# A change to a kernel

A Trainium2 kernel in raw Bass. Each change is traced through the code before it is run; then its result is given, and at the end why.

## The inputs

From the reference program:

~~~python
kernel_name = 'mk_cond_seq_d4_seqx_r4_331e31'
~~~

The reference program's inputs, by name, type and shape:

~~~text
x: float32 [16, 256, 256]
cond_1024: float32 [16, 256]
mask_BxS_bk0: bool [16, 256]
L0_cond_W_mod: float32 [256, 1536]
L0_cond_b_mod: float32 [1536]
L0_cond_W_qkv: float32 [256, 3072]
L0_cond_W_out: float32 [1024, 256]
L0_cond_b_out: float32 [256]
L0_cond_W1: float32 [256, 1024]
L0_cond_b1: float32 [1024]
L0_cond_W2: float32 [1024, 256]
L0_cond_b2: float32 [256]
L1_cond_norm1_w: float32 [256]
L1_cond_film1_w: float32 [256, 512]
L1_cond_film1_b: float32 [512]
L1_cond_q_w: float32 [256, 256]
L1_cond_q_b: float32 [256]
L1_cond_k_w: float32 [256, 256]
L1_cond_k_b: float32 [256]
L1_cond_v_w: float32 [256, 256]
L1_cond_v_b: float32 [256]
L1_cond_proj_w: float32 [256, 256]
L1_cond_proj_b: float32 [256]
L1_cond_norm2_w: float32 [256]
L1_cond_film2_w: float32 [256, 512]
L1_cond_film2_b: float32 [512]
L1_cond_mlp_w1: float32 [256, 1024]
L1_cond_mlp_b1: float32 [1024]
L1_cond_mlp_w2: float32 [1024, 256]
L1_cond_mlp_b2: float32 [256]
L2_cond_qkv_w: float32 [256, 768]
L2_cond_proj_w: float32 [256, 256]
L2_cond_proj_b: float32 [256]
L2_cond_fc1_w: float32 [256, 1024]
L2_cond_fc1_b: float32 [1024]
L2_cond_fc2_w: float32 [1024, 256]
L2_cond_fc2_b: float32 [256]
L2_cond_ada1_w: float32 [256, 256]
L2_cond_ada1_b: float32 [256]
L2_cond_ada2_w: float32 [256, 1536]
L2_cond_ada2_b: float32 [1536]
L3_cond_W_ada: float32 [256, 256]
L3_cond_b_ada: float32 [256]
L3_cond_ln1_g: float32 [256]
L3_cond_ln1_b: float32 [256]
L3_cond_Wqkv: float32 [3072, 256]
L3_cond_qn_g: float32 [64]
L3_cond_qn_b: float32 [64]
L3_cond_kn_g: float32 [64]
L3_cond_kn_b: float32 [64]
L3_cond_Wout: float32 [256, 1024]
L3_cond_mlp_g: float32 [256]
L3_cond_mlp_b: float32 [256]
L3_cond_Wgate: float32 [8, 256]
L3_cond_fc1s: float32 [8, 1024, 256]
L3_cond_b1s: float32 [8, 1024]
L3_cond_fc2s: float32 [8, 256, 1024]
L3_cond_b2s: float32 [8, 256]
~~~

## The kernel

This version passes the check below. Parts that the changes do not touch are left out, as marked.

~~~python
import math
from contextlib import ExitStack, contextmanager
import numpy as np
import concourse.bass as bass
from concourse import mybir
F32 = mybir.dt.float32
F32R = mybir.dt.float32r
U8 = mybir.dt.uint8
U32 = mybir.dt.uint32
I32 = mybir.dt.int32
ALU = mybir.AluOpType
ACT = mybir.ActivationFunctionType
AX = mybir.AxisListType
P = 128
B, N, D = 16, 256, 256
TT = N // P
# ... lines 17 to 42 left out
def semaphores(nc, g, prefix):
    ctx, made = ExitStack(), []
    def sem(name):
        made.append(ctx.enter_context(nc.semaphore(f"{prefix}_{name}")))
        return made[-1]
# ... lines 48 to 53 left out
def conditioning(nc, t, g):
    with semaphores(nc, g, "c") as sem, ExitStack() as ctx:
        sb = lambda n, s, d=F32: ctx.enter_context(nc.sbuf_tensor(f"c_{n}", s, d))
        pb = lambda n: ctx.enter_context(nc.psum_tensor(f"c_{n}_ps", [P, 512], F32))
# ... lines 58 to 62 left out
        rows_b, raw = sb("rows", [B, NROW]), sb("raw", [B, 1536])
# ... lines 64 to 199 left out
        at, raw = slice(1024 * k, 1024 * k + 1024), stage[:, k % slots, :]
        pieces.append((t[nm + "_w1"][k * P:(k + 1) * P, :], raw, raw, home[0][:, at], home[1][:, at]))
    for n in range(2):
        at, raw = slice(1024 * n, 1024 * n + 1024), stage[:, (KD + n) % slots, :]
# ... lines 204 to 269 left out
        tiles = self.g["x"][:, bass.ds(i * n, n), :]
        nc.vector.tensor_tensor(tiles, y[:, 0:n, :], tiles, ALU.add).then_inc(s["done"], 1)
def head256(nc, t, g, nm):
    with semaphores(nc, g, nm) as sem, ExitStack() as ctx:
        sb = lambda n, s, d=F32: ctx.enter_context(nc.sbuf_tensor(f"{nm}_{n}", s, d))
        pb = lambda n: ctx.enter_context(nc.psum_tensor(f"{nm}_{n}_ps", [P, 512], F32))
        qk_ps, v_ps, s_ps = [pb("qk0"), pb("qk1")], pb("v"), [pb("s0"), pb("s1")]
# ... lines 277 to 285 left out
        sq, ve, rstd = sb("sq", [P, TT]), sb("ve", [P, TT]), sb("rstd", [P, TT])
# ... lines 287 to 291 left out
        mx, nmx, total, share = sb("mx", [P, TT]), sb("nmx", [P, TT]), sb("total", [P, TT]), sb("share", [P, TT])
        prob, prob_t = sb("prob", [P, TT, N]), sb("prob_t", [P, TT, N])
        o = [sb(f"o{j}", [P, KD, N], F32R) for j in range(2)]
        scale = D ** -0.5
# ... lines 296 to 300 left out
        stats_done, aggr_done, sq_done, ve_done, rstd_done, xn_done, x_biased = (
            sem(n) for n in ("stats", "aggr", "sq", "ve", "rstd", "xn", "x_biased"))
        tp_done, xm_done, xhi_done, xlo_done = sem("tp"), sem("xm"), sem("xhi"), sem("xlo")
        qk_done, qkhi_done, qklo_done, v_done, v_taken = sem("qk"), sem("qkhi"), sem("qklo"), sem("v_done"), sem("v_taken")
        s_done, mx_done, nmx_done, p_done, share_done = sem("s_done"), sem("mx_done"), sem("nmx_done"), sem("p"), sem("share_done")
# ... lines 306 to 320 left out
            def gated_wait(s, val):
                pool.wait_ge(s, val)
                pool.sem_inc(passed, 1)
# ... lines 324 to 341 left out
        def _(act):
            A = nc.scalar.activation
# ... lines 344 to 348 left out
            def qk_hi(j, c):
# ... lines 350 to 391 left out
        def _(pe):
# ... lines 393 to 429 left out
            def scores(j, first):
                pe.wait_ge(qklo_done, KD * j + KD)
                if not first:
                    pe.wait_ge(p_done, TT * j)
                for qt in range(TT):
                    for c in range(KD):
                        last = three(s_ps[qt][:, 0:N], [x[:, c, qt * P:(qt + 1) * P] for x in q],
                                     [x[:, c, :] for x in k_], c == 0, c == KD - 1)
                    last.then_inc(s_done, 1)
# ... lines 439 to 500 left out
        def _(dve):
# ... lines 502 to 594 left out
            for c in range(KD):
                b = COL_AT["L1_cond_v_b"] + c
                V.tensor_scalar(v_diag[:, c, :], g["ident"][:], cols[:, b:b + 1], None, ALU.mult).then_inc(diag_done, 1)
            modulate(0, True)
            x_low(0)
            for n in range(4):
                dve.wait_ge(whi_done, n + 1)
                V.tensor_tensor(w_lo[:, n, :], raw[:, n, :], w_hi[:, n, :].bitcast(F32), ALU.subtract).then_inc(wlo_done, 1)
# ... lines 603 to 621 left out
def heads64_ahead(nc, t, g, sem):
    g["ahead"] = ExitStack()
    sb = lambda n, s, d=F32: g["ahead"].enter_context(nc.sbuf_tensor(n, s, d))
# ... lines 625 to 629 left out
    for half in range(2):
# ... lines 631 to 639 left out
    def scalar_share(act, m):
        if m:
            act.wait_ge(centred, m)
            nc.scalar.activation(pieces[m - 1][2], pieces[m - 1][1], ACT.Copy).then_inc(w_hi, 1)
        if m == MC:
            act.wait_ge(w_hi, MC)
    def vector_share(dve, m):
        V = nc.vector
        if m < MC:
            src = pieces[m][1]
            heads = src.rearrange("p (h d) -> p h d", d=64)
            dve.wait_ge(landed[m], 16)
            V.tensor_reduce(means[:, m, :], heads, AX.X, ALU.add).then_inc(summed, 1)
            dve.wait_ge(summed, m + 1)
            V.scalar_tensor_tensor(heads, means[:, m, :].unsqueeze(2).to_broadcast([P, 8, 64]), -1.0 / 64, heads,
                                   ALU.mult, ALU.add).then_inc(centred, 1)
        if m:
            dve.wait_ge(w_hi, m)
            V.tensor_tensor(pieces[m - 1][3], pieces[m - 1][1], pieces[m - 1][2].bitcast(F32), ALU.subtract).then_inc(w_lo, 1)
# ... lines 659 to 662 left out
def heads64(nc, t, g, nm):
    qknorm, gated = nm == "L3a", nm == "L0a"
    U, VP, PAIRS, EPS = 8, 4, 4, 1e-5
    cols = g["cols"]
    col = lambda n: cols[:, COL_AT[n]:COL_AT[n] + 1]
    with semaphores(nc, g, nm) as sem, ExitStack() as ctx:
        sb = lambda n, s, d=F32: ctx.enter_context(nc.sbuf_tensor(f"{nm}_{n}", s, d))
        pb = lambda n: ctx.enter_context(nc.psum_tensor(f"{nm}_{n}", [P, 512], F32))
        st_ps = [[pb(f"st{j}{h}") for h in range(2)] for j in range(2)]
        s_ps = [pb("s0"), pb("s1")]
        o_ps, sum_ps = pb("o"), pb("sum")
        turns = st_ps[0] + st_ps[1]
        v_bank = lambda n: ((turns[3], turns[1]) if qknorm else (turns[0], turns[1]))[n] if n < 2 else ((sum_ps, o_ps) if qknorm else (o_ps, sum_ps))[n - 2]
        qk_bank = lambda c: turns[(c if c < 6 else 2 * c - 5) % 4 if qknorm else c % 4]
        scale_bank = lambda u: turns[(2, 0, 2, 0, 2, 3, 0, 1)[u]]
        if qknorm:
            wq, wk = g["h64"]
            wv, wo = home_chunks(g["home"], 0), home_rows(g["home"], 2)
        else:
# ... lines 682 to 688 left out
        qk_hi, qk_lo = sb("qk_hi", [P, U, 512], F32R), sb("qk_lo", [P, U, 512], F32R)
        v = sb("v", [P, TT, 1024])
        mx, shift = sb("mx", [P, 2, 2, TT]), sb("shift", [P, 4, 2, TT, 64], F32R)
        prob = sb("prob", [P, 4, 2, 512])
# ... lines 693 to 695 left out
        o_hi, o_lo, o32 = sb("o_hi", [P, 2, 512], F32R), sb("o_lo", [P, 2, 512], F32R), sb("o32", [P, 2, 512])
        xm, xn = prob[:, 2, 0, :].rearrange("p (k n) -> p k n", n=N), prob[:, 2, 1, :].rearrange("p (t d) -> p t d", d=D)
        if qknorm:
            raw = g["raw"]
            o_raw = raw[:, PAIRS:U, :]
            sq = prob[:, 0:2, :, :].rearrange("p s h n -> p (s h) n")
# ... lines 702 to 708 stand in the diff
            gate, y = sb("gate", [P, 2, D]), sb("y", [P, TT, D])
            weights = home_weights(nc, t, g, "L0m", sb("w_stage", [P, 2, 1024])[:])
        landed, v_landed, o_landed = ([sem(f"{x}{n}") for n in range(size)] for x, size in (("landed", 8), ("vland", 2), ("oland", 2)))
        hi_done, lo_done, pre, made, spread_in, spread_done = (sem(x) for x in (
            "hi_done", "lo_done", "pre", "made", "spread_in", "spread_done"))
        wv_hi, wv_done, wo_hi, wo_done, rows_made = (sem(x) for x in ("wv_hi", "wv_done", "wo_hi", "wo_done", "rows_made"))
        stats_done, aggr_done, ve_done, rstd_done, xn_done = (sem(x) for x in ("stats", "aggr", "ve", "rstd", "xn"))
        ln_done, xm_done, xhi_done, xlo_done = sem("ln"), sem("xm"), sem("xhi"), sem("xlo")
        qk_done, qkhi_done, qklo_done, vps_done, v_done = (sem(x) for x in ("qk", "qkhi", "qklo", "vps", "v"))
        s_done, mx_done, shift_done, half_done, st_done, p_done = (sem(x) for x in ("s", "mx", "shift", "half", "st", "p"))
        pv_done, sums_done, o_done = sem("pv"), sem("sums"), sem("o")
        rsum_done, rsum_hi_done, both_done, halves_done = sem("rsum"), sem("rsum_hi"), sem("both"), sem("halves")
        over_done, on_done, ohi_done, olo_done = sem("over"), sem("on"), sem("ohi"), sem("olo")
        out_done, taken, gate_in, xh_done, ep_done = (sem(x) for x in ("out", "taken", "gate_in", "xh", "ep"))
        passed, passed_dve = sem("passed"), sem("passed_dve")
        if qknorm:
# ... lines 725 to 731 stand in the diff
                for k in range(KD):
                    at = slice(512 * half, 512 * half + 512)
# ... lines 734 to 743 stand in the diff
                sp.dma_start(dst, src).then_inc(landed[n], 16)
            for k in range(KD):
                sp.dma_start(v_stage[k], t[nm + "_wv"][k * P:(k + 1) * P, :]).then_inc(v_landed[k], 16)
            if gated:
# ... lines 748 to 751 left out
            heads = t["spread_" + nm][0:2 * U, :]
            by_sum = heads.rearrange("(r q) n -> q r n", q=4)
            for q in range(4):
                for low in range(2):
# ... lines 756 to 766 stand in the diff
                else:
                    sp.wait_ge(wv_done, 2)
                sp.dma_start(o_stage.rearrange("p (c n) -> p c n", n=D),
                             t[nm + "_wo"][4 * n * P:4 * (n + 1) * P, :].rearrange("(c p) n -> p c n", p=P)).then_inc(o_landed[n], 16)
            if gated:
# ... lines 772 to 783 left out
            if qknorm:
                sp.wait_ge(qklo_done, U * B)
# ... lines 786 to 789 left out
        def _(pool):
            def gated_wait(s, val):
                pool.wait_ge(s, val)
                pool.sem_inc(passed, 1)
# ... lines 794 to 810 left out
            for k in range(KD):
                gated_wait(wv_hi, k + 1)
                nc.gpsimd.tensor_tensor(wv[1][:, k, :], v_stage[k], wv[0][:, k, :].bitcast(F32), ALU.subtract).then_inc(wv_done, 1)
            def output_weights():
                for n in range(2):
                    src, cs = o_stage.rearrange("p (c n) -> p c n", n=D), slice(4 * n, 4 * n + 4)
                    gated_wait(o_landed[n], 16)
                    nc.gpsimd.tensor_copy(wo[0][:, cs, :], src).then_inc(wo_hi, 1)
                    gated_wait(wo_hi, n + 1)
                    nc.gpsimd.tensor_tensor(wo[1][:, cs, :], src, wo[0][:, cs, :].bitcast(F32), ALU.subtract).then_inc(wo_done, 1)
# ... lines 821 to 828 stand in the diff
                    nc.gpsimd.tensor_tensor(shift[:, u % 4, :, :, :], neg64[:].unsqueeze(1).unsqueeze(1).to_broadcast([P, 2, TT, 64]),
                                            mx[:, u % 2, :, :].unsqueeze(3).to_broadcast([P, 2, TT, 64]), ALU.mult).then_inc(shift_done, 1)
                def body(i):
# ... lines 832 to 834 left out
                    shift_of(i, 6)
                    shift_of(i, 7)
# ... lines 837 to 844 stand in the diff
                body(B - 1)
            else:
                def body(i):
                    for p in range(3):
# ... lines 849 to 856 stand in the diff
                body(B - 1)
        @block.scalar
        def _(act):
            A = nc.scalar.activation
            def x_hi(i):
                act.wait_ge(xm_done, i + 1)
                A(xt[0][:], xm, ACT.Copy).then_inc(xhi_done, 1)
            def row_high(j):
                act.wait_ge(rsum_done, j + 1)
                A(rsum_hi[:], rsum[:], ACT.Identity, scale=sign[:]).then_inc(rsum_hi_done, 1)
            def o_high(j, n):
# ... lines 868 to 870 left out
                A(o_hi[:, n % 2, :], o32[:, n % 2, :], ACT.Copy).then_inc(ohi_done, 1)
            def body(i, first, final):
                def qk_high(c):
                    act.wait_ge(qk_done, U * i + c + 1)
                    A(qk_hi[:, c, :], qk_bank(c)[:], ACT.Copy).then_inc(qkhi_done, 1)
                def raw_copy(c):
                    act.wait_ge(qk_done, U * i + c + 1)
                    if c >= PAIRS and not first:
# ... lines 879 to 891 stand in the diff
                        act.wait_ge(wv_done, 2)
                    A(lnv, sum_ps[:], ACT.Ln, bias=eps_col[:], scale=1.0 / 64).then_inc(lnv_done, 1)
# ... lines 894 to 900 stand in the diff
                    A(qk_hi[:, u, N:2 * N], raw[:, u, N:2 * N], ACT.Identity, bias=col("kn_b2")).then_inc(qkhi_done, 1)
                def v_copy(n):
                    tt, c0 = n % 2, 512 * (n // 2)
                    act.wait_ge(vps_done, VP * i + n + 1)
                    A(v[:, tt, c0:c0 + 512], v_bank(n)[:], ACT.Copy).then_inc(v_done, 1)
                def exp(u, h):
                    act.wait_ge(st_done, 2 * (U * i + u) + h + 1)
                    A(prob[:, u % 4, h, :], st_ps[u % 2][h][:], ACT.Exp, scale=64 ** -0.5).then_inc(p_done, 1)
                def output(p):
                    act.wait_ge(pv_done, PAIRS * i + p + 1)
                    if qknorm:
                        act.wait_ge(qklo_done, U * i + PAIRS + p + 1)
                    A(o_raw[:, p, :], o_ps[:], ACT.Copy).then_inc(o_done, 1)
                for c in range(U):
                    if c == 1 and not first:
                        row_high(i - 1)
                    if qknorm and c >= 3 and c < 7 and not first:
                        o_high(i - 1, c - 3)
                    if not qknorm and c >= 4 and not first:
                        o_high(i - 1, c - 4)
                    if qknorm:
# ... lines 922 to 928 left out
                if qknorm:
# ... lines 930 to 937 left out
                    v_copy(0)
                    v_copy(1)
# ... lines 940 to 955 stand in the diff
                        if not final:
                            x_hi(i + 1)
                        if qknorm:
                            qn_high(6)
                            qn_high(7)
                    if gated and final:
                        for n in {0: (0,), 1: (1,), 3: (2, 3)}.get(p, ()):
                            weights[1](act, n)
# ... lines 964 to 970 stand in the diff
            for k in range(KD):
                act.wait_ge(v_landed[k], 16)
                A(wv[0][:, k, :], v_stage[k], ACT.Copy).then_inc(wv_hi, 1)
            act.wait_ge(spread_in, SPREADS)
            ins = A(spread[:], spread32, ACT.Copy)
            if qknorm:
                ins = A(spread_q[:], spread_q32, ACT.Copy)
# ... lines 978 to 988 left out
        def _(pe):
            mm = nc.tensor.matmul
            def three(out, lhs, rhs, start, stop):
                mm(out, lhs[0], rhs[0], start=start, stop=False, skip_group_check=True)
                mm(out, lhs[1], rhs[0], start=False, stop=False, skip_group_check=True)
                return mm(out, lhs[0], rhs[1], start=False, stop=stop, skip_group_check=True)
            def transposes(j):
                pe.wait_ge(xn_done, j + 1)
                for k in range(KD):
                    for tt in range(TT):
                        last = nc.tensor.transpose(sum_ps[:, k * N + tt * P:k * N + (tt + 1) * P],
                                                   xn[:, tt, k * P:(k + 1) * P], g["ident"][:])
                last.then_inc(ln_done, 1)
            def over(j, n):
                bank = s_ps[n % 2]
# ... lines 1004 to 1021 left out
            rows = lambda h: slice(64 * h, 64 * h + 64)
            def body(i, first, final):
                def qk(c, j=i):
                    if gated and first and c == 4:
                        pe.wait_ge(lo_done, 8)
                    if c >= 4:
                        pe.wait_ge(sq_done if qknorm else qklo_done, U * j + ((1, 2, 4, 6)[c - 4] if qknorm else c - 3))
                    for part, w in ((0, wq), (1, wk)):
                        for k in range(KD):
                            last = three(qk_bank(c)[:, part * N:(part + 1) * N],
                                         [w[j][:, k, c * P:(c + 1) * P] for j in range(2)],
# ... lines 1033 to 1050 stand in the diff
                    if n < 2:
                        pe.wait_ge(sq_done if qknorm else qklo_done, U * i + n + (7 if qknorm else 5))
                    elif n == 2 and qknorm:
                        pe.wait_ge(lnv_done, 2 * i + 2)
                    elif n == (3 if qknorm else 2):
                        if not first:
                            pe.wait_ge(taken, i)
                    elif not final:
# ... lines 1059 to 1063 left out
                def qk_scale(u):
                    if first and u == 0:
                        pe.wait_ge(spread_done, 1)
                    if u in (0, 4):
                        pe.wait_ge(rqlo_done, 2 * i + 1 + u // 4)
                    if u == 0:
                        pe.wait_ge(sq_done, U * i + 3)
                    elif u == 1:
                        pe.wait_ge(sq_done, U * i + 5)
                    elif u in (5, 7):
                        pe.wait_ge(v_done, VP * i + (u - 3) // 2)
                    else:
                        pe.wait_ge(qn_done, U * i + {2: 1, 3: 2, 4: 3, 6: 4}[u])
                    mm(scale_bank(u)[:], spread_q[:, u * P:(u + 1) * P], rq[u // 4], start=True, stop=True).then_inc(scale_done, 1)
                def scores(u):
                    if qknorm:
                        pe.wait_ge(qkhi_done, U * i + u + 1)
                    if u:
                        pe.wait_ge(mx_done, 2 * (U * i + u))
                    elif not first:
                        pe.wait_ge(on_done, PAIRS * i)
                    for qt in range(TT):
                        for h in range(2):
                            last = mm(s_ps[h][:, qt * N:(qt + 1) * N], qk_hi[rows(h), u, qt * P:(qt + 1) * P],
                                      qk_hi[rows(h), u, N:2 * N], start=True, stop=True, skip_group_check=True)
                            if qt == TT - 1:
                                last.then_inc(s_done, 1)
                def scores_t(u):
                    if u >= 2:
                        pe.wait_ge(p_done, 2 * (U * i + u) - 2)
                    elif qknorm:
                        pe.wait_ge(qn_done, U * (i + 1))
                    else:
                        pe.wait_ge(v_done, VP * i + 2)
                    if qknorm:
                        pe.wait_ge(qklo_done, U * i + u + 1)
                    for kt in range(TT):
# ... lines 1101 to 1108 stand in the diff
                    return mm(out, g["ones_r"][rows(r), :], diag, start=False, stop=(r != h), skip_group_check=True)
                def row_part(p):
                    if p + 1 < PAIRS:
                        scores(2 * p + 2)
                    scores_t(2 * p)
                    scores_t(2 * p + 1)
# ... lines 1115 to 1126 stand in the diff
                            subtract(u, h, 1 - h).then_inc(st_done, 1)
                def column_part(p):
                    if p == 0:
                        pe.wait_ge(v_done, VP * (i + 1))
                    else:
                        pe.wait_ge(o_done, PAIRS * i + p)
                    for u in (2 * p, 2 * p + 1):
                        pe.wait_ge(p_done, 2 * (U * i + u) + 2)
                        for kt in range(TT):
                            for h in range(2):
                                hd = 2 * u + h
                                last = mm(o_ps[rows(h), (u % 2) * N:(u % 2 + 1) * N], v[:, kt, hd * 64:(hd + 1) * 64],
                                          prob[:, u % 4, h, kt * N:(kt + 1) * N], start=(kt == 0), stop=(kt == TT - 1),
                                          skip_group_check=True)
                    last.then_inc(pv_done, 1)
                def sums(p, halved):
                    if halved:
                        pe.wait_ge(halves_done, 3 * i + p + 1)
                    else:
                        pe.wait_ge(p_done, 2 * (U * i + 2 * p) + 4)
                    for kt in range(1 if halved else TT):
                        for odd in range(2):
# ... lines 1149 to 1155 stand in the diff
                def last_over(n):
                    if not first:
# ... lines 1158 to 1169 left out
                if qknorm:
# ... lines 1171 to 1174 left out
                    last_over(1)
                    next_norm()
# ... lines 1177 to 1183 stand in the diff
                    qk(6)
                    qk_scale(0)
                    last_project(1)
# ... lines 1187 to 1197 stand in the diff
                    values(1)
                    scores(1)
# ... lines 1200 to 1203 left out
                else:
# ... lines 1205 to 1214 left out
                        pe.wait_ge(wv_done, 2)
                    values(0)
                    last_project(1)
                    scores(0)
                    values(1)
                    last_project(2)
                    scores(1)
                    last_project(3)
                row_part(0)
                if not qknorm:
                    values(2)
# ... lines 1226 to 1231 stand in the diff
                    pe.wait_ge(p_done, 2 * (U * i + 6) + 1)
                    qk(0, i + 1)
                sums(3, False)
                column_part(3)
                sums(2, True)
# ... lines 1237 to 1239 left out
            if gated:
# ... lines 1241 to 1243 left out
            pe.wait_ge(wo_done, 2)
# ... lines 1245 to 1254 left out
        def _(dve):
# ... lines 1256 to 1267 left out
            def normalise(j):
                dve.wait_ge(rstd_done, j + 1)
                for tt in range(TT):
                    ins = V.tensor_scalar(xn[:, tt, :], tile(j * TT + tt), mv[:, tt, 0:1], rstd[:, tt:tt + 1],
                                          ALU.subtract, ALU.mult)
                ins.then_inc(xn_done, 1)
            def modulate(j):
                dve.wait_ge(ln_done, j + 1)
                at = MOD_AT[nm]
                for k in range(KD):
                    ins = V.tensor_scalar(xm[:, k, :], sum_ps[:, k * N:(k + 1) * N], column(at + k, j),
                                          column(at + 2 + k, j), ALU.mult, ALU.add)
                ins.then_inc(xm_done, 1)
            def x_low(j):
                dve.wait_ge(xhi_done, j + 1)
                V.tensor_tensor(xt[1][:], xm, xt[0][:].bitcast(F32), ALU.subtract).then_inc(xlo_done, 1)
            def reciprocals(j):
                dve.wait_ge(sums_done, j + 1)
                V.reciprocal(rsum[:], sum_ps[:, 0:N]).then_inc(rsum_done, 1)
# ... lines 1287 to 1289 left out
            def over(j, n):
# ... lines 1291 to 1295 left out
                V.tensor_tensor(o32[:, n % 2, :], o_raw[:, n, :], s_ps[n % 2][:], ALU.mult).then_inc(on_done, 1)
            def o_low(j, n):
                dve.wait_ge(ohi_done, PAIRS * j + n + 1)
                V.tensor_tensor(o_lo[:, n % 2, :], o32[:, n % 2, :], o_hi[:, n % 2, :].bitcast(F32), ALU.subtract).then_inc(olo_done, 1)
            def take(j):
# ... lines 1301 to 1303 left out
                if gated:
# ... lines 1305 to 1313 left out
            def body(i, first, final):
                def qk_low(c):
                    dve.wait_ge(qkhi_done, U * i + c + 1)
                    V.tensor_tensor(qk_lo[:, c, :], qk_bank(c)[:], qk_hi[:, c, :].bitcast(F32), ALU.subtract).then_inc(qklo_done, 1)
                def qk_scaled(u):
                    dve.wait_ge(scale_done, U * i + u + 1)
                    V.tensor_tensor(raw[:, u, :], raw[:, u, :], scale_bank(u)[:], ALU.mult).then_inc(qn_done, 1)
                def qn_low(u):
                    dve.wait_ge(qkhi_done, U * i + u + 1)
                    for part, name in ((0, "qn_b2"), (1, "kn_b2")):
                        at = slice(part * N, part * N + N)
                        ins = V.scalar_tensor_tensor(qk_lo[:, u, at], raw[:, u, at], col(name), qk_hi[:, u, at].bitcast(F32),
                                                     ALU.add, ALU.subtract)
                    ins.then_inc(qklo_done, 1)
                def maxes(u):
                    if u >= 2 or not first:
                        dve.wait_ge(shift_done, U * i + u - 1)
                    for h in range(2):
                        dve.wait_ge(s_done, 2 * (U * i + u) + h + 1)
                        V.tensor_reduce(mx[:, u % 2, h, :], s_ps[h][:].rearrange("p (t n) -> p t n", t=TT), AX.X, ALU.max).then_inc(mx_done, 1)
                    if not qknorm:
                        dve.wait_ge(mx_done, 2 * (U * i + u) + 2)
                        V.tensor_tensor(shift[:, u % 4, :, :, :], neg64[:].unsqueeze(1).unsqueeze(1).to_broadcast([P, 2, TT, 64]),
# ... lines 1337 to 1343 stand in the diff
                def last_o_low(n):
                    if not first:
# ... lines 1346 to 1350 left out
                if not qknorm:
# ... lines 1352 to 1356 left out
                if qknorm:
# ... lines 1358 to 1374 left out
                    maxes(0)
                    rq_low(1)
                    maxes(1)
                    for u in range(4, U):
                        qk_scaled(u)
                else:
# ... lines 1381 to 1391 left out
                    last_o_low(1)
                    qk_low(6)
                    last_over(3)
                    last_o_low(2)
                    qk_low(7)
                    last_o_low(3)
                    maxes(0)
                    maxes(1)
                for p in range(PAIRS):
                    if p + 1 < PAIRS:
                        maxes(2 * p + 2)
                    if p == 1 and not final:
# ... lines 1404 to 1406 left out
                    if qknorm and p < 3:
                        qn_low(2 * p + 2)
                    if p + 1 < PAIRS:
                        maxes(2 * p + 3)
                    if qknorm and p < 3:
                        qn_low(2 * p + 3)
                    if p == 1 and gated and not first:
                        add(i - 1)
                    if gated and final:
                        for n in {1: (0,), 2: (1,), 3: (2, 3)}.get(p, ()):
                            weights[2](dve, n)
            if qknorm:
                V.memset(eps_col[:], EPS).then_inc(consts, 1)
# ... lines 1420 to 1425 stand in the diff
            x_low(0)
            def remainder(n):
                dve.wait_ge(hi_done, n + 1)
                V.tensor_tensor(pieces[n][3], pieces[n][1], pieces[n][2].bitcast(F32), ALU.subtract).then_inc(lo_done, 1)
# ... lines 1430 to 1433 left out
            dve.wait_ge(wo_done, 2)
# ... lines 1435 to 1443 left out
            if gated:
                add(B - 1)
def heads16_ahead(nc, t, g, sem):
    nm, U = "L2a", 4
    g["ahead"] = ExitStack()
    sb = lambda n, s, d=F32: g["ahead"].enter_context(nc.sbuf_tensor(n, s, d))
# ... lines 1450 to 1458 left out
    v, mx = sb("L2a_v", [P, TT, 16, 32]), sb("L2a_mx", [P, 2, TT, P], F32R)
# ... lines 1460 to 1480 left out
        for at in (0, 64):
# ... lines 1482 to 1501 left out
        for n, (row, c) in enumerate(((0, 17), (64, 17), (32, 0))):
# ... lines 1503 to 1505 left out
        G.tensor_copy(sum_sel[:, 0:4], g["ident"][:].rearrange("p (h d) -> p h d", d=32)[:, :, 16]).then_inc(made, 1)
        G.tensor_copy(sum_sel[:, 4:32], g["ident"][:, 16:17].to_broadcast([P, 28])).then_inc(made, 1)
        pool.wait_ge(made, 18)
    def scalar_share(act, m):
        A = nc.scalar.activation
# ... lines 1511 to 1521 left out
        V = nc.vector
# ... lines 1523 to 1534 left out
def heads16(nc, t, g):
    nm, U, PIECES, EPS, VW = "L2a", 4, 2, 1e-5, 512
    with semaphores(nc, g, nm) as sem, ExitStack() as ctx:
        sb = lambda n, s, d=F32: ctx.enter_context(nc.sbuf_tensor(f"{nm}_{n}", s, d))
        pb = lambda n: ctx.enter_context(nc.psum_tensor(f"{nm}_{n}", [P, 512], F32))
        st_ps = [[pb(f"st{j}{h}") for h in range(2)] for j in range(2)]
        s_ps = [pb("s0"), pb("s1")]
# ... lines 1542 to 1544 left out
        wq, wk, wv, wo, spread, sum_sel, aug_sel, aug, neg_r, masks, v, mx, y_bias = g["h16"]
# ... lines 1546 to 1548 left out
        qk_hi, qk_lo = sb("qk_hi", [P, U, 512], F32R), sb("qk_lo", [P, U, 512], F32R)
        prob = sb("prob", [P, 4, 512])
        o_raw, o32 = sb("o_raw", [P, PIECES, 512]), sb("o32", [P, PIECES, 512])
# ... lines 1552 to 1557 left out
        qk_done, qkhi_done, qklo_done, vps_done, v_done = (sem(x) for x in ("qk", "qkhi", "qklo", "vps", "v"))
        s_done, mx_done, mxt_done, shift_done, st_done, p_done = (sem(x) for x in ("s", "mx", "mxt", "shift", "st", "p"))
# ... lines 1560 to 1585 left out
            def gated_wait(s, val):
                pool.wait_ge(s, val)
                pool.sem_inc(passed, 1)
# ... lines 1589 to 1628 left out
        def _(act):
            A = nc.scalar.activation
# ... lines 1631 to 1677 left out
        def _(pe):
# ... lines 1679 to 1712 left out
            rows = lambda w, h: slice(64 * (w % 2) + 32 * h, 64 * (w % 2) + 32 * h + 32)
# ... lines 1714 to 1719 left out
            def scores(pair, w):
                c = w // 2 % U
                for qt in range(TT):
                    for h in range(2):
                        last = mm(s_ps[h][:, qt * N:(qt + 1) * N], qk_hi[rows(w, h), c, qt * P:(qt + 1) * P],
                                  qk_hi[rows(w, h), c, N:2 * N], start=True, stop=True)
                        if qt == TT - 1:
                            last.then_inc(s_done, 1)
# ... lines 1728 to 1731 left out
            def body(i, first, final):
                def scores_t(w):
                    for kt in range(TT):
                        ks = slice(N + kt * P, N + (kt + 1) * P)
# ... lines 1736 to 1833 left out
        def _(dve):
# ... lines 1835 to 1869 left out
            def maxes(pair, w):
                for h in range(2):
                    dve.wait_ge(s_done, 2 * pair + h + 1)
                    at = 64 * (w % 2) + 32 * h
                    V.tensor_reduce(mx[:, w // 2 % 2, :, at], s_ps[h][:].rearrange("p (t n) -> p t n", t=TT), AX.X, ALU.max).then_inc(mx_done, 1)
# ... lines 1875 to 1930 left out
def mlp(nc, t, g, nm, norm, eps, ahead=None):
    gated = nm != "L1m"
    late = nm == "L2m"
    with semaphores(nc, g, nm) as sem, ExitStack() as ctx:
        sb = lambda n, s, d=F32: ctx.enter_context(nc.sbuf_tensor(f"{nm}_{n}", s, d))
        pb = lambda n: ctx.enter_context(nc.psum_tensor(f"{nm}_{n}", [P, 512], F32))
# ... lines 1937 to 1980 left out
            def gated_wait(s, val):
                pool.wait_ge(s, val)
                pool.sem_inc(passed, 1)
# ... lines 1984 to 2165 left out
def route(nc, t, g, out, moe):
    with semaphores(nc, g, "r") as sem, ExitStack() as ctx:
        sb = lambda n, s, d=F32: ctx.enter_context(nc.sbuf_tensor(f"r_{n}", s, d))
        pb = lambda n: ctx.enter_context(nc.psum_tensor(f"r_{n}", [P, 512], F32))
# ... lines 2170 to 2177 left out
        same, same_b = sb("same", [P, E]), sb("same_b", [P, HALF, E], BF16)
# ... lines 2179 to 2209 left out
        def _(sp):
# ... lines 2211 to 2214 left out
            rows = t["token_rows"].rearrange("(t p) r -> p t r", p=P)
# ... lines 2216 to 2229 left out
                nc.gpsimd.tensor_copy(shifts[0:LOW, j, LOW * j:LOW * (j + 1)], g["ident"][0:LOW, 0:LOW]).then_inc(shifts_made, 1)
# ... lines 2231 to 2294 left out
                    last = nc.tensor.transpose(back_ps[h][:, tt * P:(tt + 1) * P], lgs[:, h, tt * P:(tt + 1) * P], g["ident"][:])
# ... lines 2296 to 2314 left out
            nc.tensor.transpose(thr_ps[:, 0:P], thr_wide[:].bitcast(F32), g["ident"][:]).then_inc(thr_done, 1)
# ... lines 2316 to 2352 left out
            step(V.tensor_reduce(same[:], g["ident"][:].rearrange("p (t e) -> p e t", e=E), AX.X, ALU.add))
# ... lines 2354 to 2471 left out
def experts(nc, t, g, out, moe):
    nm = "moe"
    with semaphores(nc, g, nm) as sem, ExitStack() as ctx:
        sb = lambda n, s, d=F32: ctx.enter_context(nc.sbuf_tensor(f"{nm}_{n}", s, d))
        pb = lambda n: ctx.enter_context(nc.psum_tensor(f"{nm}_{n}", [P, 512], F32))
# ... lines 2477 to 2514 left out
            def gated_wait(s, val):
                pool.wait_ge(s, val)
                pool.sem_inc(passed, 1)
# ... lines 2518 to 2622 left out
                    last = nc.tensor.transpose(tp_ps[k][:, s * P:(s + 1) * P], xn[:, s, k * P:(k + 1) * P], g["ident"][:])
# ... lines 2624 to 2630 left out
        def _(dve):
# ... lines 2632 to 2658 left out
            def low(e, hi_done, dst, src, done):
# ... lines 2660 to 2723 left out
        sb = lambda n, s, d=F32: ctx.enter_context(nc.sbuf_tensor(n, s, d))
        sem = lambda n: ctx.enter_context(nc.semaphore(n))
        g = {"x": sb("x_sb", [P, TILES, D]), "cols": sb("cols_sb", [P, NCOL]), "mod": sb("mod_sb", [P, NMOD, B + 2]),
             "ident": sb("ident_sb", [P, P]), "ones": sb("ones", [P, P]), "ones_r": sb("ones_r", [P, P], F32R),
# ... lines 2728 to 2732 left out
        g.update(home=[sb(f"home{j}", [P, 2048], F32R) for j in range(4)], home_in=[sem(f"home_in{n}") for n in range(4)],
                 home_hi=sem("home_hi"), home_lo=sem("home_lo"))
# ... lines 2735 to 2821 left out
    for n, heads, width in (("L0a", 16, 64), ("L1a", 1, 256), ("L2a", 16, 32), ("L3a", 16, 64)):
# ... lines 2823 to 2826 left out
def kernel(**inputs):
# ... lines 2828 to 2834 left out
    t["token_rows"] = nc.dram_tensor("token_rows", (B * N, ROW), F32, kind="Internal").ap()
# ... lines 2836 to 2839 left out
~~~

## The check

Each version is built for the chip and then run in the instruction-level simulator with its race detector on. The run must end, and the outputs must be finite and agree with the reference within bounds. A version can fail by a data race, a semaphore race, a deadlock, NaN or inf, wrong values, a read of memory that it has not written, or a refusal by the build. The simulator fills memory that was never written with NaN and refuses most reads of bytes that still belong to an earlier tile. The race detector takes semaphore waits and drains, with what follows from them, as order. Queue order serves between TensorE's matmuls and transposes, except in the row-tile case below; on another engine it does not order a compute instruction's write after an earlier compute instruction's read, whatever the distance. It also counts as data races, when nothing orders them, two engines on one PSUM bank and 32-partition quadrant, reads included; two matmuls from different row tiles of one tiling mode into one bank and quadrant; and two Pool instructions in which different Q7 cores both read or both write the same 16 partitions, the cores being counted from each operand's start partition. A wait on an engine's compute instruction covers its earlier compute instructions. Most reads of SBUF or PSUM bytes last written under another tensor's name are refused, padding included.

## Change 1, to the kernel above

~~~diff
--- before.py
+++ after.py
@@ -702,7 +702,8 @@
             lnv, rstdq = prob[:, 3, 0, :], prob[:, 3, 1, :]
             rq = [sb("rq", [P, 512], F32R)[:], shift[:, 2:4, :, :, :].rearrange("p s h t q -> p (s h t q)")]
             spread_q = sb("spread_q", [P, U * P], F32R)
-            eps_col = sb("eps_col", [P, 1])
+            eps_col, var_sel = sb("eps_col", [P, 1]), sb("var_sel", [P, 2, 32])
+            low_half, sign_q = sb("low_half", [P, 1]), sb("sign_q", [P, 1])
         else:
             o_raw = sb("o_raw", [P, PAIRS, 512])[:]
         if gated:
@@ -725,7 +726,7 @@
             consts = sem("consts")
             raw_done, sq_done, var_done, lnv_done, rstdq_done, rqhi_done, rqlo_done = (
                 sem(x) for x in ("raw", "sq", "var", "lnv", "rstdq", "rqhi", "rqlo"))
-            scale_done, qn_done = sem("scale"), sem("qn")
+            scale_done, qn_done, sel_made = sem("scale"), sem("qn"), sem("sel_made")
         pieces = []
         for half in range(2 * gated):
             for j, (name, w) in enumerate((("_wq", wq), ("_wk", wk))):
@@ -734,10 +735,11 @@
                     pieces.append((t[nm + name][k * P:(k + 1) * P, at], v[:, j, 512 * k:512 * k + 512] if half else prob[:, j, k, :],
                                    w[0][:, k, at], w[1][:, k, at]))
         o_stage = o32[:].rearrange("p a n -> p (a n)")
+        half_sums = o32[:].rearrange("p a (h n) -> p a h n", h=2)
         v_stage = [prob[:, 3, :, :].rearrange("p h n -> p (h n)"), o_stage]
         block = ctx.enter_context(nc.Block())
         spread32, spread_q32 = (o_raw[:, 2 * j:2 * j + 2, :].rearrange("p c n -> p (c n)") for j in range(2))
-        SPREADS = 128 + 64 * qknorm
+        SPREADS = 128 + 128 * qknorm
         @block.sync
         def _(sp):
             for n, (src, dst, _, _) in enumerate(pieces):
@@ -756,11 +758,11 @@
                     at_row = 32 * q + PAIRS * low
                     sp.dma_start(spread32[at_row:at_row + PAIRS, :], by_sum[q]).then_inc(spread_in, 16)
             if qknorm:
-                by_var = heads.rearrange("(r e h) n -> e r h n", e=2, h=2)
-                for half in range(2):
-                    for e in range(2):
-                        at = 64 * half + 32 * e
-                        sp.dma_start(spread_q32[at:at + U, :], by_var[e].rearrange("r h n -> r h n")).then_inc(spread_in, 16)
+                by_var = heads.rearrange("(r e h) n -> e r h n", e=4, h=2)
+                for low in range(2):
+                    for e in range(4):
+                        at = 32 * e + 16 * low
+                        sp.dma_start(spread_q32[at:at + 4, :], by_var[e].rearrange("r h n -> r h n")).then_inc(spread_in, 16)
             for n in range(2):
                 if n:
                     sp.wait_ge(wo_done, 1)
@@ -821,8 +823,13 @@
             def halves(i, p):
                 gated_wait(pv_done, PAIRS * i + p + 1)
                 both = prob[:, 2 * p % 4:2 * p % 4 + 2, :, :]
-                nc.gpsimd.tensor_tensor(both[:, :, :, 0:N], both[:, :, :, 0:N], both[:, :, :, N:2 * N], ALU.add).then_inc(halves_done, 1)
+                nc.gpsimd.tensor_tensor(half_sums, both[:, :, :, 0:N], both[:, :, :, N:2 * N], ALU.add).then_inc(halves_done, 1)
             if qknorm:
+                nc.gpsimd.memset(var_sel[:], 0.0).then_inc(sel_made, 1)
+                gated_wait(sel_made, 1)
+                for r in range(2):
+                    for at in (2 * r, 16 + 2 * r):
+                        nc.gpsimd.tensor_copy(var_sel[:, r, at:at + 2], g["pair_sel"][:, 30:32]).then_inc(sel_made, 1)
                 gated_wait(made, 2 + 2 * PAIRS)
                 def shift_of(i, u):
                     gated_wait(mx_done, 2 * (U * i + u) + 2)
@@ -837,8 +844,8 @@
                     halves(i, 1)
                     halves(i, 2)
                 token_rstd(1)
+                output_weights()
                 body(0)
-                output_weights()
                 with pool.Fori(1, B - 1) as i:
                     token_rstd(i + 1)
                     body(i)
@@ -849,8 +856,8 @@
                         halves(i, p)
                     tail(i)
                 token_rstd(1)
+                output_weights()
                 body(0)
-                output_weights()
                 with pool.Fori(1, B - 1) as i:
                     token_rstd(i + 1)
                     body(i)
@@ -879,13 +886,13 @@
                         act.wait_ge(on_done, PAIRS * (i - 1) + c - PAIRS + 1)
                     A(raw[:, c, 0:N], qk_bank(c)[:, 0:N], ACT.Identity, scale=col("qn_g2"))
                     A(raw[:, c, N:2 * N], qk_bank(c)[:, N:2 * N], ACT.Identity, scale=col("kn_g2")).then_inc(raw_done, 1)
-                    if c >= 4:
-                        act.wait_ge(var_done, (U // 2) * i + (c - 4) // 2 + 1)
+                    if c == 4:
+                        act.wait_ge(var_done, 2 * i + 1)
                     elif c == 0 and not first:
                         act.wait_ge(sums_done, i)
                     A(sq[:, c % 4, :], qk_bank(c)[:], ACT.Square).then_inc(sq_done, 1)
                 def norm_rows(half):
-                    act.wait_ge(var_done, (U // 2) * i + 2 * half + 2)
+                    act.wait_ge(var_done, 2 * i + half + 1)
                     if half:
                         act.wait_ge(rqlo_done, 2 * i + 1)
                     elif first:
@@ -894,7 +901,7 @@
                     act.wait_ge(lnv_done, 2 * i + half + 1)
                     A(rstdq, lnv, ACT.Exp, scale=-0.5).then_inc(rstdq_done, 1)
                     act.wait_ge(rstdq_done, 2 * i + half + 1)
-                    A(rq[half], rstdq, ACT.Copy).then_inc(rqhi_done, 1)
+                    A(rq[half], rstdq, ACT.Identity, scale=sign_q[:]).then_inc(rqhi_done, 1)
                 def qn_high(u):
                     act.wait_ge(qn_done, U * i + u + 1)
                     A(qk_hi[:, u, 0:N], raw[:, u, 0:N], ACT.Identity, bias=col("qn_b2"))
@@ -940,16 +947,19 @@
                 for p in range(PAIRS + 1):
                     if p == 1 and not final:
                         act.wait_ge(xlo_done, i + 2)
+                    if p in (2, 3):
+                        act.wait_ge(halves_done, 3 * i + p - 1)
                     if p < PAIRS:
                         exp(2 * p, 0)
                         exp(2 * p, 1)
                         exp(2 * p + 1, 0)
+                        if p:
+                            exp(2 * p + 1, 1)
                     if p:
                         output(p - 1)
                     else:
                         v_copy(3 if qknorm else 2)
-                    if p < PAIRS:
-                        exp(2 * p + 1, 1)
+                        exp(1, 1)
                     if p == 0:
                         if not qknorm:
                             v_copy(3)
@@ -964,7 +974,7 @@
             if qknorm:
                 nc.scalar.preload_act_table_set("natural_log_exp_and_others")
             x_hi(0)
-            act.wait_ge(rows_made, 2)
+            act.wait_ge(rows_made, 4 if qknorm else 2)
             for n, (_, src, hi, _) in enumerate(pieces):
                 act.wait_ge(landed[n], 16)
                 A(hi, src, ACT.Copy).then_inc(hi_done, 1)
@@ -1033,18 +1043,18 @@
                                          [xt[j][:, k, :] for j in range(2)], k == 0, k == KD - 1)
                     last.then_inc(qk_done, 1)
                 def variances(r):
-                    pe.wait_ge(sq_done, U * i + 2 * r + 2)
+                    pe.wait_ge(sq_done, U * i + 4 * r + 4)
+                    if r == 0 and first:
+                        pe.wait_ge(sel_made, 5)
                     if r == 0 and not final:
                         pe.wait_ge(xm_done, i + 2)
                     elif r == 0:
                         pe.wait_ge(rsum_done, i)
-                    elif r == 2:
+                    else:
                         pe.wait_ge(lnv_done, 2 * i + 1)
-                    for half in range(2):
-                        for e in range(2):
-                            at = 64 * half + 32 * e
-                            last = mm(sum_ps[at:at + 32, :], g["pair_sel"][:, 30 - 2 * r:62 - 2 * r], sq[:, (2 * r + e) % 4, :],
-                                      start=(r == 0), stop=(r == U // 2 - 1), skip_group_check=True)
+                    for e in range(4):
+                        last = mm(sum_ps[32 * e:32 * e + 32, :], var_sel[:, r, :], sq[:, e, :],
+                                  start=(r == 0), stop=(r == 1), skip_group_check=True)
                     last.then_inc(var_done, 1)
                 def values(n):
                     tt, c0 = n % 2, 512 * (n // 2)
@@ -1101,8 +1111,10 @@
                         ks = slice(N + kt * P, N + (kt + 1) * P)
                         for n, (a, b) in enumerate(((qk_hi, qk_hi), (qk_lo, qk_hi), (qk_hi, qk_lo))):
                             for h in range(2):
-                                mm(st_ps[u % 2][h][:, kt * N:(kt + 1) * N], a[rows(h), u, ks], b[rows(h), u, 0:N],
-                                   start=(kt == 0 and n == 0), stop=False, skip_group_check=True)
+                                last = mm(st_ps[u % 2][h][:, kt * N:(kt + 1) * N], a[rows(h), u, ks], b[rows(h), u, 0:N],
+                                          start=(kt == 0 and n == 0), stop=False, skip_group_check=True)
+                    if u % 2:
+                        last.then_inc(half_done, 1)
                 def subtract(u, h, r):
                     out = st_ps[u % 2][h][:].rearrange("p (k t q) -> p k t q", k=TT, t=TT)[:, :, :, 64 * r:64 * r + 64]
                     diag = shift[rows(r), u % 4, h, :, :].unsqueeze(1).to_broadcast([64, TT, TT, 64])
@@ -1115,12 +1127,9 @@
                     for u in (2 * p, 2 * p + 1):
                         pe.wait_ge(shift_done, U * i + u + 1)
                         for h in range(2):
-                            last = subtract(u, h, h)
-                    last.then_inc(half_done, 1)
+                            subtract(u, h, h)
                     if p + 1 < PAIRS:
                         scores(2 * p + 3)
-                    if p >= 2:
-                        sums(p - 2, True)
                     pe.wait_ge(half_done, PAIRS * i + p + 1)
                     for u in (2 * p, 2 * p + 1):
                         for h in range(2):
@@ -1149,7 +1158,7 @@
                             for h in range(2):
                                 at = 64 * odd + 32 * h
                                 last = mm(sum_ps[at:at + 32, 0:N], sum_sel[:, p, :],
-                                          prob[:, (2 * p + odd) % 4, h, kt * N:(kt + 1) * N],
+                                          half_sums[:, odd, h, :] if halved else prob[:, (2 * p + odd) % 4, h, kt * N:(kt + 1) * N],
                                           start=(p == 0), stop=(p == 2), skip_group_check=True)
                     if p == 2:
                         last.then_inc(sums_done, 1)
@@ -1177,7 +1186,6 @@
                     qk(4)
                     last_project(0)
                     variances(0)
-                    variances(1)
                     last_over(2)
                     qk(5)
                     last_over(3)
@@ -1187,11 +1195,10 @@
                     qk_scale(1)
                     qk(7)
                     qk_scale(2)
-                    variances(2)
                     if first:
                         pe.wait_ge(wv_done, 2)
                     values(0)
-                    variances(3)
+                    variances(1)
                     qk_scale(3)
                     scores(0)
                     last_project(2)
@@ -1226,6 +1233,8 @@
                 values(3)
                 for p in range(1, PAIRS):
                     row_part(p)
+                    if p >= 2:
+                        sums(p - 2, True)
                     column_part(p - 1)
                 if not final:
                     pe.wait_ge(xlo_done, i + 2)
@@ -1337,7 +1346,7 @@
                                         mx[:, u % 2, :, :].unsqueeze(3).to_broadcast([P, 2, TT, 64]), ALU.mult).then_inc(shift_done, 1)
                 def rq_low(half):
                     dve.wait_ge(rqhi_done, 2 * i + half + 1)
-                    V.tensor_tensor(rq[half][64:128, :], rstdq[64:128, :], rq[half][64:128, :].bitcast(F32), ALU.subtract).then_inc(rqlo_done, 1)
+                    V.scalar_tensor_tensor(rq[half], rstdq, low_half[:], rq[half].bitcast(F32), ALU.mult, ALU.add).then_inc(rqlo_done, 1)
                 def last_over(n):
                     if not first:
                         over(i - 1, n)
@@ -1420,6 +1429,10 @@
             V.tensor_reduce(low_row[:], g["ident"][:].rearrange("p (q r) -> p q r", r=32)[:, :, PAIRS:2 * PAIRS], AX.XY, ALU.add).then_inc(rows_made, 1)
             dve.wait_ge(rows_made, 1)
             V.tensor_scalar(sign[:], low_row[:], -2.0, 1.0, ALU.mult, ALU.add).then_inc(rows_made, 1)
+            if qknorm:
+                V.tensor_reduce(low_half[:], g["ident"][:].rearrange("p (q r) -> p q r", r=32)[:, :, 16:32], AX.XY, ALU.add).then_inc(rows_made, 1)
+                dve.wait_ge(rows_made, 3)
+                V.tensor_scalar(sign_q[:], low_half[:], -2.0, 1.0, ALU.mult, ALU.add).then_inc(rows_made, 1)
             moments(0)
             normalise(0)
             modulate(0)
~~~

### Trace

1. Hunks in diff order.
- 702: adds `var_sel` [P,2,32], `low_half` and `sign_q` (SBUF).
- 725: adds semaphore `sel_made`.
- 734: adds `half_sums`, a view of `o32`. `o_stage` is a view of the same tensor. `SPREADS` becomes 256 for qknorm.
- 756: eight DMAs of four rows each into `spread_q32`.
- 821: `halves` writes `half_sums`; Pool builds `var_sel`.
- 837, 849: `output_weights()` moves ahead of `body(0)` in both branches.
- 879, 894: ACT waits on `var_done` are recounted; `rq` is scaled by `sign_q`.
- 940: `exp` is reordered and gains waits on `halves_done`.
- 964: `rows_made` 4.
- 1033: `variances` has two rounds into `sum_ps`.
- 1101, 1115: the `half_done` increment moves from the own-row `subtract` to `scores_t`; `sums` leaves `row_part`.
- 1149: halved sums read `half_sums`.
- 1177, 1187, 1226: calls re-placed.
- 1337, 1420: `rq_low` over all partitions; DVE makes `low_half` and `sign_q`.

2. Do the new selector rows match the spread rows? Round r, chunk 4r+e, writes row 32e+2r+h and its copy at 32e+16+2r+h. `by_var` splits heads as `(r e h)` with e=4, so head 8r+2e+h goes to row 32e+16·low+2r+h. These agree. Eight DMAs of 16 add 128, and 128+128=256. The zero fill of the other rows of `spread_q32` lies in lines left out.

3. Who writes `var_sel` before PE reads it? One memset, then four copies after `gated_wait(sel_made, 1)`, give 5. PE has `pe.wait_ge(sel_made, 5)` in the first round. The copied columns 30:32 are those that `30 - 2 * r` formerly placed at 2r. Each core keeps its own partitions.

4. Do the variance counts work? Round 0 waits for `sq_done` 8i+4 and leaves `var_done` 2i+1. ACT at c == 4 waits for exactly that before it overwrites `sq[:, 0]`, and c=5..7 follow in its stream. `norm_rows(0)` reads rows that hold chunks 0..3; the round-1 rows are 0 then, and Ln with the eps bias is finite. Round 1 waits for `lnv_done` 2i+1, so it does not write under the Ln. `norm_rows(1)` waits for 2i+2. Round 1 needs `sq_done` 8i+8 after `qk(7)`, which is already issued. No cycle.

5. `rq`: partitions with p%32 < 16 hold hi, times +1. The others hold -hi, and `rstdq * low_half + rq` makes them rstd - hi, while the upper ones keep 0 + hi. All operands start at partition 0 in SBUF. `rows_made` reaches 4 by 1, 2, 3, 4 with a wait on 3 between.

6. Is the single `half_sums` buffer overwritten while PE reads it? `halves(i, 1)` waits for `pv_done` 4i+2, from `column_part(1)`, and PE issues `sums(0, True)` before it. Matmuls complete in program order, so this holds. `halves(i, 2)` stands likewise behind `sums(1, True)`. `exp` for u=4 writes slot 0 after `halves_done` 3i+1, u=6 after 3i+2. ACT at p=2 needs `column_part(0)`, which needs `exp` of u 0 and 1, so there is likely no deadlock.

7. `o32` in the first iteration of the gated branch (L0a). Pool's last `output_weights` instruction reads `src`, a view of `o32`, and increments `wo_done` to 2. The next Pool engine instruction is `halves(0, 0)`, which writes `half_sums` in the same bytes after `gated_wait(pv_done, 1)`. Does that wait imply the subtract ended? In the earlier order Pool reached `output_weights` only after `halves(0, 2)`, which needs `pv_done` 3. A wait for `wo_done` 2 ahead of that point would have hung the passing code, so none exists there, and no later Pool instruction lies between. Pool queue order does not order a write after a read under the check. This is a write-after-read race. In L3a, `shift_of` lies between and PE waits for `shift_done`, so that case is ordered.

8. What did `half_done` protect? The own-row part is `subtract(u, h, h)`: stationary `ones_r[rows(h), :]`, 64 partitions, so row tile h, into `st_ps[u % 2][h]`. The later part is `subtract(u, h, 1 - h)`: row tile 1-h into the same bank, all 128 output partitions. Previously the last own-row subtract incremented `half_done`, and `pe.wait_ge(half_done, PAIRS * i + p + 1)` came after it, so the two row tiles were separated by a completion.

9. Run it now for i=0, p=0. `scores_t(0)` and `scores_t(1)`; the latter's last matmul makes `half_done` 1. Then `shift_done` 1, subtract(0,0,0), subtract(0,1,1), `shift_done` 2, subtract(1,0,0), subtract(1,1,1), none with an increment. `scores(3)` follows, into `s_ps`, behind `mx_done`, which comes from DVE's reductions of earlier scores and not from the subtracts. The wait for `half_done` 1 can already be met. Then subtract(0,0,1) writes `st_ps[0][0]` from rows 64..127.

10. Does anything else order subtract(1,1,1), row tile 1 into `st_ps[1][1]`, before subtract(1,1,0), row tile 0 into the same bank? The wait covers `scores_t` and what precedes it, not the subtract issued after it. `st_done` comes only with the later one. At p=3 there is not even a `scores` between. The Trainium skill's PSUM page says that two TensorE writes from different row tiles of one tiling mode into one bank and quadrant collide, and that software must synchronise them. The check lets queue order serve except across row tiles. The pair is therefore unordered for every u and every iteration, in both L0a and L3a.

11. Remaining places. `sums` reads `half_sums` in [P,256] slices, matching `sum_ps[..., 0:N]`. `sums(0, True)` starts after `values(2)` or `values(3)` have used `sum_ps`, with `column_part(0)` having waited for `v_done` 4(i+1). The second ACT `exp` of an odd u before `output` needs only `st_done`, already issued.

12. Weighing: the own-row and other-row subtracts into one PSUM bank are unordered on every schedule, starting in the first pair of L0a. The Pool write over `o_stage` is a second fault of the same class, met slightly later. The counts and values elsewhere agree. The forecast is a data race.

Verdict before the run: it fails with a data race (chance of passing: 4 in 100).

### Result

The version failed with a data race.

~~~text
PsumBankConflict: PSUM bank conflict (core 0): PE WRITE(L0a_st00) and the earlier PE WRITE(L0a_st00) both use PSUM bank 0, partitions 0-31, and nothing orders them: the earlier instruction is PE instruction #203 and engine PE is only synchronized with PE instructions through #202. PSUM collision: two Tensor Engine matmuls from different row tiles (stationary operands at SBUF partitions 0 and 64, tiling mode 64x128) write the same PSUM bank quadrant (partitions 0-127 and 0-127) without ordering. The PE array runs different row tiles of one tiling mode concurrently; on trn2 this is NRT error 1004 (PSUM_COLLISION) at 4 or more fp32 columns per matmul and silently wrong sums at 1-2 columns.
Prior Instruction I-954 :  PE Matmult wait:S[L0a_shift]>=1 out=[dt.float32@L0a_st00_set:[[512, 128], [128, 4], [1, 64]]] in=[dt.float32r@L0a_shift_set:[[1024, 64], [0, 2], [1, 128]], dt.float32r@ones_r_set:[[128, 64], [1, 128]]] start_tensor_calc=False stop_tensor_calc=False tile_size=(64, 128) tile_position=(0, 0) 
Current Instruction I-965 :  PE Matmult wait:S[L0a_half]>=1 out=[dt.float32@L0a_st00_set+64:[[512, 128], [128, 4], [1, 64]]] in=[dt.float32r@L0a_shift_set+65536:[[1024, 64], [0, 2], [1, 128]], dt.float32r@ones_r_set+8192:[[128, 64], [1, 128]]] start_tensor_calc=False stop_tensor_calc=True tile_size=(64, 128) tile_position=(64, 0)  update:S[L0a_st]++1
~~~

## Trying a fix

Steps 8 to 10 found it: PE #203, I-954 (tile_position 0,0), and I-965 (64,0) write L0a_st00, while L0a_half>=1 covers PE only through #202. The repair must count the own-row subtracts. Step 7's Pool overwrite of `o_stage` also needs a wait for `wo_done` 2.

~~~diff
--- before.py
+++ after.py
@@ -821,4 +821,5 @@
                     gated_wait(wo_hi, n + 1)
                     nc.gpsimd.tensor_tensor(wo[1][:, cs, :], src, wo[0][:, cs, :].bitcast(F32), ALU.subtract).then_inc(wo_done, 1)
+                pool.wait_ge(wo_done, 2)
             def halves(i, p):
                 gated_wait(pv_done, PAIRS * i + p + 1)
@@ -1112,8 +1113,6 @@
                         for n, (a, b) in enumerate(((qk_hi, qk_hi), (qk_lo, qk_hi), (qk_hi, qk_lo))):
                             for h in range(2):
-                                last = mm(st_ps[u % 2][h][:, kt * N:(kt + 1) * N], a[rows(h), u, ks], b[rows(h), u, 0:N],
-                                          start=(kt == 0 and n == 0), stop=False, skip_group_check=True)
-                    if u % 2:
-                        last.then_inc(half_done, 1)
+                                mm(st_ps[u % 2][h][:, kt * N:(kt + 1) * N], a[rows(h), u, ks], b[rows(h), u, 0:N],
+                                   start=(kt == 0 and n == 0), stop=False, skip_group_check=True)
                 def subtract(u, h, r):
                     out = st_ps[u % 2][h][:].rearrange("p (k t q) -> p k t q", k=TT, t=TT)[:, :, :, 64 * r:64 * r + 64]
@@ -1128,5 +1127,6 @@
                         pe.wait_ge(shift_done, U * i + u + 1)
                         for h in range(2):
-                            subtract(u, h, h)
+                            last = subtract(u, h, h)
+                    last.then_inc(half_done, 1)
                     if p + 1 < PAIRS:
                         scores(2 * p + 3)
~~~

The last own-row subtract of each pair again makes `half_done` 4i+p+1, and its completion covers the seven-matmul-old and newer own-row writes before the other row tile starts. The Pool wait names its own already issued subtract, so it adds no cycle and leaves `passed` alone. The risk left is an order or count in the moved sums, the selector rows or the left-out lines that the early collision hid. Chance of passing: 82 in 100.

The patched version passed the check.

The run confirms that the patched version passes the check; it was not run on a chip. The patch cures the collision by ordering the own-row subtracts before the other row tile, and gives up only the early increment in `scores_t`. The `wo_done` wait was not tested alone, and in L3a, where `shift_of` already orders the write, it is extra order. The forecast's "seven-matmul-old" is wrong for the increment: the first own-row subtract is three matmuls before the one that carries it.

## Why change 1 failed

The deciding rule is in the Trainium skill's PSUM page: software must order different row tiles of one tiling mode in one bank and quadrant. In the passing kernel `last = subtract(u, h, h)` followed by `last.then_inc(half_done, 1)`, with the `pe.wait_ge` on `half_done` after it, ordered them.

The hazard is real on a chip. Each matmul writes 4 x 64 = 256 columns, above the 4 at which the page gives error 1004. Other matmuls stand between the pairs, so whether two would really overlap is not run.

The trace in hindsight. The forecast was right, and steps 8 to 10 decided it. The bank in the message is that of step 9's pair.

Step 7's second fault was not reached in the failing run. The patched version adds a wait for `wo_done` 2 in the same patch, so no run shows that fault alone. Step 7's claim that no earlier wait exists is an inference about left-out lines, though a sound one.

Step 2 left the zero fill of `spread_q32` open. The failing run did not settle it; the patched version leaves those lines as they are and passes, so the check finds no fault there.

To carry over. When a semaphore increment moves to an earlier TensorE instruction, list the matmuls that now lie between it and its wait, and check whether any shares a PSUM bank and quadrant with a later matmul from another row tile, since queue order does not serve there.
